# A change to a kernel

A Trainium2 kernel in Tile for eight cores. Each change is traced through the code before it is run; then its result is given, and at the end why.

## The inputs

From the reference program:

~~~python
kernel_name = 'mk_xattn_seq_d1_seqx_r4_64a91f'
~~~

The reference program's inputs, by name, type and shape, before any split over the cores:

~~~text
x: bfloat16 [16, 112, 320]
ctx_2048: bfloat16 [16, 375, 512]
fside_S_0: bfloat16 [112]
L0_xattn_W_q: bfloat16 [320, 320]
L0_xattn_W_k: bfloat16 [512, 320]
L0_xattn_W_v: bfloat16 [512, 320]
L0_xattn_W_k_ip: bfloat16 [512, 320]
L0_xattn_W_v_ip: bfloat16 [512, 320]
L0_xattn_W_out: bfloat16 [320, 320]
L0_xattn_b_out: bfloat16 [320]
~~~

## The kernel

This version passes the check below.

~~~python
from contextlib import ExitStack
from concourse import mybir
from concourse.libnrt import (
    PhysicalAddress,
    get_dma_mask_from_physical,
    logical_to_physical_core_id,
)
F32 = mybir.dt.float32
BF = mybir.dt.bfloat16
ACT = mybir.ActivationFunctionType
ALU = mybir.AluOpType
AX = mybir.AxisListType
ET = mybir.EngineType
S, C, E, H, DH, T, NIP = 112, 320, 512, 20, 16, 371, 4
TB = 124
NT = (124, 124, 123)
VW_ = 21
CH = 4
CW = CH * S
CS = (128, 128, 64)
LSC = 2.0 ** 20
GROUPS = [list(range(8))]
def input_shard_spec():
    b8 = ("core_a", "core_b", "hbm")
    return {"x": (b8, None, None), "ctx_2048": (b8, None, None)}
def kernel(tc, ins, outs):
    nc = tc.nc
    x, ctx, fside = ins["x"], ins["ctx_2048"], ins["fside_S_0"]
    W = {k: ins["L0_xattn_" + k] for k in ("W_q", "W_k", "W_v", "W_k_ip", "W_v_ip", "W_out", "b_out")}
    out = outs[0]
    PE, V, A, G, SP = nc.tensor, nc.vector, nc.scalar, nc.gpsimd, nc.sync
    with ExitStack() as st:
        sb = st.enter_context(tc.sbuf_pool(name="sb", bufs=1))
        ps_s = st.enter_context(tc.psum_pool(name="ps_s", bufs=3))
        ps_y = st.enter_context(tc.psum_pool(name="ps_y", bufs=2))
        ps_m = st.enter_context(tc.psum_pool(name="ps_m", bufs=2))
        ps_r = st.enter_context(tc.psum_pool(name="ps_r", bufs=1))
        def t(shape, dt, name):
            return sb.tile(shape, dt, name=name)
        def bank(kind, shape, dt=F32):
            return {"s": ps_s, "y": ps_y, "m": ps_m, "r": ps_r}[kind].tile(shape, dt, name=kind)
        cx = [t([TB, 3, E], BF, f"cx{b}") for b in range(2)]
        ip_sb = t([8, E], BF, "ip_sb")
        wk = t([128, 4, C], BF, "wk")
        wv = t([128, 4, C + 8], BF, "wv")
        wki = t([128, 4, C], BF, "wki")
        wvi = t([128, 4, C], BF, "wvi")
        wq = t([80, 4, C], BF, "wq")
        wo = t([128, 3, C], BF, "wo")
        x_sb = t([S, 2, C], BF, "x_sb")
        bb = t([1, C], BF, "bb")
        fs_b = t([S, 1], BF, "fs_b")
        fs = t([S, 1], F32, "fs")
        wz = t([128, 512], BF, "wz")
        ident = t([128, 128], BF, "ident")
        m8 = t([128, 8], F32, "m8")
        ones = t([128, 1], BF, "ones")
        onr = t([1, S], BF, "onr")
        NPT = 3
        PT = [t([TB, 3, CW + 16], BF, f"PT{i}") for i in range(NPT)]
        PR = [t([TB, 3, CW + 16], BF, f"PR{i}") for i in range(NPT)]
        kT = [t([128, 3, 3 * TB], BF, f"kT{b}") for b in range(2)]
        qb = [t([128, 3, 8, S], BF, f"qb{b}") for b in range(2)]
        va = [t([TB, 3, H, VW_], BF, f"va{b}") for b in range(2)]
        gat = [t([S, 7, C], BF, f"gat{b}") for b in range(2)]
        cT = [t([128, 4, 3 * TB], BF, f"cT{b}") for b in range(2)]
        U = [[t([TB, 3 * TB], BF, f"U{b}{i}") for i in range(3)] for b in range(2)]
        xT = t([80, 4, 2 * S], BF, "xT")
        qT = t([128, 3, 2 * S], BF, "qT")
        ipn = t([8, E], BF, "ipn")
        sq = t([8, E], F32, "sq")
        n2 = t([8, 1], F32, "n2")
        ipT = t([128, 4, 8], BF, "ipT")
        bdk = t([128, 3, 2, 8, 4], BF, "bdk")
        bdv = t([128, 3, 2, 8, 4], BF, "bdv")
        aip = t([S, 2, 80], F32, "aip")
        VWt = [t([80, C], BF, f"VW{b}") for b in range(2)]
        osb = [t([S, C], BF, f"osb{b}") for b in range(2)]
        oview = out.rearrange("(r b) s c -> b s r c", b=2)
        def w512(w):
            return w[:, :].rearrange("(k p) c -> p k c", p=128)
        R = {}
        def setup():
            cv = ctx[0, 0:372, :].rearrange("(p j) e -> p j e", j=3)
            SP.dma_start(out=cx[0][:, 0:2, :], in_=cv[:, 0:2, :])
            A.dma_start(out=x_sb[:, 0, :], in_=x[0, :, :])
            SP.dma_start(out=cx[0][:, 2, :], in_=cv[:, 2, :])
            A.dma_start(out=wq[:], in_=W["W_q"][:, :].rearrange("(k p) c -> p k c", p=80))
            A.preload_act_table_set("natural_log_exp_and_others")
            SP.dma_start(out=wk[:], in_=w512(W["W_k"]))
            SP.dma_start(out=wv[:, :, 0:C], in_=w512(W["W_v"]))
            SP.dma_start(out=cx[1][:], in_=ctx[1, 0:372, :].rearrange("(p j) e -> p j e", j=3))
            SP.dma_start(out=x_sb[:, 1, :], in_=x[1, :, :])
            SP.dma_start(out=wki[:], in_=w512(W["W_k_ip"]))
            SP.dma_start(out=wvi[:], in_=w512(W["W_v_ip"]))
            SP.dma_start(out=wo[:, 0:2, :], in_=W["W_out"][0:256, :].rearrange("(k p) c -> p k c", p=128))
            SP.dma_start(out=wo[0:64, 2, :], in_=W["W_out"][256:320, :])
            V.memset(wz[:], 0.0)
            pz = bank("y", [128, 512])
            for _ in range(6):
                PE.matmul(pz[:], lhsT=wz[:, 0:128], rhs=wz[:], start=True, stop=True)
            G.memset(ident[:], 1.0)
            G.affine_select(out=ident[:], in_=ident[:], pattern=[[-1, 128]], compare_op=ALU.is_equal,
                            fill=0.0, base=0, channel_multiplier=1)
            G.memset(m8[:], DH ** -0.5)
            G.affine_select(out=m8[:], in_=m8[:], pattern=[[-16, 8]], compare_op=ALU.is_ge,
                            fill=0.0, base=0, channel_multiplier=1)
            G.affine_select(out=m8[:], in_=m8[:], pattern=[[16, 8]], compare_op=ALU.is_ge,
                            fill=0.0, base=15, channel_multiplier=-1)
            for b in range(2):
                G.dma_start(out=ip_sb[4 * b:4 * b + 4, :], in_=ctx[b, 371:375, :])
            G.memset(ones[:], 1.0)
            G.memset(onr[:], 1.0)
            for i in range(NPT):
                G.memset(PT[i][:, :, CW:CW + 16], 0.0)
                G.memset(PR[i][:, :, CW:CW + 16], 0.0)
            for b in range(2):
                G.memset(va[b][:, :, :, 16:17], 1.0)
                G.memset(kT[b][64:128, 2, :], 0.0)
                G.memset(qb[b][64:128, 2, :, :], 0.0)
            G.dma_start(out=fs_b[:], in_=fside[:].unsqueeze(1))
            G.dma_start(out=bb[:], in_=W["b_out"][:].unsqueeze(0))
        def ctrans(b, kinds=("s", "s"), js=(0, 1, 2), pc=None):
            if pc is None:
                pc = [bank(kinds[i], [128, 2, 3 * TB], BF) for i in range(2)]
            for j in js:
                for k in range(4):
                    PE.transpose(pc[k // 2][:, k % 2, j * TB:(j + 1) * TB], cx[b][:, j, 128 * k:128 * (k + 1)], ident[0:TB, 0:TB])
            return pc
        def cevac(b, pc):
            V.tensor_copy(out=cT[b][:, 0:2, :], in_=pc[0][:])
            if b == 0:
                A.copy(out=cT[b][:, 2:4, :], in_=pc[1][:])
            else:
                V.tensor_copy(out=cT[b][:, 2:4, :], in_=pc[1][:])
        def xtrans(b, kind="m"):
            bs = slice(b * S, (b + 1) * S)
            px = bank(kind, [80, 4, S], BF)
            for k in range(4):
                PE.transpose(px[:, k, :], x_sb[:, b, 80 * k:80 * k + 80], ident[0:S, 0:S])
            V.tensor_copy(out=xT[:, :, bs], in_=px[:])
        def qproj(b, kind="m"):
            bs = slice(b * S, (b + 1) * S)
            pq = bank(kind, [128, 3, S])
            for i in range(3):
                for k in range(4):
                    PE.matmul(pq[0:CS[i], i, :], lhsT=wq[:, k, 128 * i:128 * i + CS[i]], rhs=xT[:, k, bs],
                              start=k == 0, stop=k == 3)
            return pq
        def qblk(b, i, pq):
            bs = slice(b * S, (b + 1) * S)
            n = CS[i]
            nh = n // 16
            eng, src = (V, pq[0:n, i, :]) if b == 0 else (G, qT[0:n, i, bs])
            eng.tensor_tensor(out=qb[b][0:n, i, 0:nh, :], in0=src.unsqueeze(1).broadcast_to([n, nh, S]),
                              in1=m8[0:n, 0:nh].unsqueeze(2).broadcast_to([n, nh, S]), op=ALU.mult)
        def qcopy(b, pq):
            bs = slice(b * S, (b + 1) * S)
            A.copy(out=qT[:, 0:2, bs], in_=pq[:, 0:2, :])
            A.copy(out=qT[0:64, 2, bs], in_=pq[0:64, 2, :])
        def kproj(b, i, kind="m"):
            pk = bank(kind, [128, 3 * TB])
            for k in range(4):
                PE.matmul(pk[0:CS[i]], lhsT=wk[:, k, 128 * i:128 * i + CS[i]], rhs=cT[b][:, k, :], start=k == 0, stop=k == 3)
            A.copy(out=kT[b][0:CS[i], i, :], in_=pk[0:CS[i]])
        def gram(b, i, kind="m"):
            pg = bank(kind, [TB, 3 * TB])
            for k in range(4):
                PE.matmul(pg[:, i * TB:], lhsT=cT[b][:, k, i * TB:(i + 1) * TB], rhs=cT[b][:, k, i * TB:], start=k == 0, stop=k == 3)
            V.tensor_copy(out=U[b][i][:, i * TB:(i + 1) * TB], in_=pg[:, i * TB:(i + 1) * TB])
            if i < 2:
                A.mul(out=U[b][i][:, (i + 1) * TB:], in_=pg[:, (i + 1) * TB:], mul=2.0)
        def vproj(b, j, kind="m"):
            pv = bank(kind, [TB, C + 8])
            for k in range(4):
                PE.matmul(pv[:], lhsT=cT[b][:, k, j * TB:(j + 1) * TB], rhs=wv[:, k, :], start=k == 0, stop=k == 3)
            A.copy(out=va[b][:, j, :, 0:16], in_=pv[:, 0:C].rearrange("p (h d) -> p h d", d=16))
            V.tensor_copy(out=va[b][:, j, :, 17:21], in_=pv[:, C + 4 * b:C + 4 * b + 4].unsqueeze(1).broadcast_to([TB, H, 4]))
        def ip_norm():
            V.tensor_tensor(out=sq[:], in0=ip_sb[:], in1=ip_sb[:], op=ALU.mult)
            V.tensor_reduce(out=n2[:], in_=sq[:], axis=AX.X, op=ALU.add)
            V.tensor_scalar(out=n2[:], in0=n2[:], scalar1=1e-24, scalar2=None, op0=ALU.max)
            A.activation(out=n2[:], in_=n2[:], func=ACT.Ln, scale=LSC)
            A.activation(out=n2[:], in_=n2[:], func=ACT.Exp, scale=-0.5)
            V.tensor_scalar(out=ipn[:], in0=ip_sb[:], scalar1=n2[:], scalar2=0.5 * LSC, op0=ALU.mult, op1=ALU.mult)
        def ip_trans(kind="m"):
            pt = bank(kind, [128, 8, 8], BF)
            for k in range(4):
                PE.transpose(pt[:, k, :], ip_sb[:, 128 * k:128 * (k + 1)], ident[0:8, 0:8])
                PE.transpose(pt[:, 4 + k, :], ipn[:, 128 * k:128 * (k + 1)], ident[0:8, 0:8])
            V.tensor_copy(out=wv[:, :, C:C + 8], in_=pt[:, 4:8, :])
            V.tensor_copy(out=ipT[:], in_=pt[:, 0:4, :])
        def ip_kv(wt, bd, kind="m"):
            pk = bank(kind, [128, 3, 2, 4])
            for i in range(3):
                for k in range(4):
                    PE.matmul(pk[0:CS[i], i], lhsT=wt[:, k, 128 * i:128 * i + CS[i]], rhs=ipT[:, k, :], start=k == 0, stop=k == 3)
            for i in range(3):
                n, nh = CS[i], CS[i] // 16
                for b in range(2):
                    V.tensor_tensor(out=bd[0:n, i, b, 0:nh, :], in0=pk[0:n, i, b, :].unsqueeze(1).broadcast_to([n, nh, 4]),
                                    in1=m8[0:n, 0:nh].unsqueeze(2).broadcast_to([n, nh, 4]), op=ALU.mult)
        def ip_score(b, kind="m"):
            pa = bank(kind, [S, 80])
            for i in range(3):
                n, nh = CS[i], CS[i] // 16
                PE.matmul(pa[:, 32 * i:32 * i + 4 * nh], lhsT=qT[0:n, i, b * S:(b + 1) * S], rhs=bdk[0:n, i, b, 0:nh, :], start=True, stop=True)
            V.tensor_copy(out=aip[:, b, :], in_=pa[:])
        def ip_vw(b, kind="m"):
            pw = bank(kind, [80, C])
            for i in range(3):
                n, nh = CS[i], CS[i] // 16
                PE.matmul(pw[32 * i:32 * i + 4 * nh, :], lhsT=bdv[0:n, i, b, 0:nh, :], rhs=wo[0:n, i, :], start=True, stop=True)
            A.mul(out=VWt[b][:], in_=pw[:], mul=DH ** 0.5)
        def scores(b, c, nb):
            i, half = c // 2, c % 2
            for j in range(3):
                s_ = bank("s", [128, 512])
                PE.matmul(s_[0:NT[j], 0:CW], lhsT=kT[b][:, i, j * TB:j * TB + NT[j]],
                          rhs=qb[b][:, i, 4 * half:4 * half + 4, :], start=True, stop=True)
                A.activation(out=PT[nb][0:NT[j], j, 0:CW], in_=s_[0:NT[j], 0:CW], func=ACT.Exp)
        def ymul(b, nb, j):
            P_, Q_ = PT[nb], PR[nb]
            y_ = bank("y", [128, 512])
            for i2 in range(j + 1):
                PE.matmul(y_[0:NT[j], 0:CW], lhsT=U[b][i2][0:NT[i2], j * TB:j * TB + NT[j]],
                          rhs=P_[0:NT[i2], i2, 0:CW], start=i2 == 0, stop=i2 == j)
            V.tensor_tensor(out=Q_[0:NT[j], j, 0:CW], in0=y_[0:NT[j], 0:CW], in1=P_[0:NT[j], j, 0:CW], op=ALU.mult)
        def pv_(b, c, nb):
            for hh in range(CH):
                h = CH * c + hh
                for j in range(3):
                    PE.matmul(R[b][:, h * VW_:(h + 1) * VW_], lhsT=PT[nb][0:NT[j], j, hh * S:hh * S + 128],
                              rhs=va[b][0:NT[j], j, h, :], start=j == 0, stop=j == 2)
        def presum(nb):
            Q_ = PR[nb]
            G.tensor_tensor(out=Q_[:, 0, 0:CW], in0=Q_[:, 0, 0:CW], in1=Q_[:, 1, 0:CW], op=ALU.add)
            G.tensor_tensor(out=Q_[0:NT[2], 0, 0:CW], in0=Q_[0:NT[2], 0, 0:CW], in1=Q_[0:NT[2], 2, 0:CW], op=ALU.add)
        def nsq(b, c, nb, js):
            for hh in range(CH):
                h = CH * c + hh
                for j in js:
                    PE.matmul(R[b][:, 420 + h:421 + h], lhsT=PR[nb][0:NT[j], j, hh * S:hh * S + 128],
                              rhs=ones[0:NT[j], :], start=j == 0, stop=j == js[-1])
        tl = [dict() for _ in range(2)]
        def tail_a(b):
            d, r = tl[b], R[b]
            rv = r[0:S, 0:420].rearrange("p (h w) -> p h w", w=VW_)
            rz = d["rz"] = t([S, H], F32, f"rz{b}")
            V.reciprocal(out=rz[:], in_=rv[:, :, 16])
            at = d["at"] = t([S, H, DH], BF, f"at{b}")
            V.tensor_tensor(out=at[:], in0=rv[:, :, 0:16], in1=rz[:].unsqueeze(2).broadcast_to([S, H, DH]), op=ALU.mult)
            rz2 = d["rz2"] = t([S, H], F32, f"rz2{b}")
            V.tensor_tensor(out=rz2[:], in0=rz[:], in1=rz[:], op=ALU.mult)
            gs = d["gs"] = t([S, H, 4], F32, f"gs{b}")
            V.tensor_tensor(out=gs[:], in0=rv[:, :, 17:21], in1=rz[:].unsqueeze(2).broadcast_to([S, H, 4]), op=ALU.mult)
        def tail_b(b):
            d, r = tl[b], R[b]
            w_ = d["w"] = t([S, H], F32, f"w{b}")
            V.tensor_tensor(out=w_[:], in0=r[0:S, 420:440], in1=d["rz2"][:], op=ALU.mult)
            V.tensor_scalar(out=w_[:], in0=w_[:], scalar1=1e-24, scalar2=None, op0=ALU.max)
            A.activation(out=w_[:], in_=w_[:], func=ACT.Ln, scale=LSC)
            A.activation(out=w_[:], in_=w_[:], func=ACT.Exp, scale=-0.5)
        def tail_at(b, kind="m"):
            d = tl[b]
            aT = d["aT"] = t([128, 3, S], BF, f"aT{b}")
            pa = bank(kind, [128, 3, S], BF)
            for i in range(3):
                PE.transpose(pa[0:CS[i], i, :], d["at"][:, 8 * i:8 * i + CS[i] // 16, :], ident[0:S, 0:S])
            A.copy(out=aT[:, 0:2, :], in_=pa[:, 0:2, :])
            A.copy(out=aT[0:64, 2, :], in_=pa[0:64, 2, :])
        def tail_c(b):
            d = tl[b]
            fu = d["fu"] = t([S, H, 4], F32, f"fu{b}")
            V.tensor_tensor(out=fu[:], in0=d["gs"][:], in1=d["w"][:].unsqueeze(2).broadcast_to([S, H, 4]), op=ALU.mult)
            V.tensor_tensor(out=fu[:], in0=fu[:], in1=aip[:, b, :].rearrange("p (h n) -> p h n", n=4), op=ALU.add)
            mx = d["mx"] = t([S, H], F32, f"mx{b}")
            V.tensor_reduce(out=mx[:], in_=fu[:], axis=AX.X, op=ALU.max)
            V.tensor_tensor(out=fu[:], in0=fu[:], in1=mx[:].unsqueeze(2).broadcast_to([S, H, 4]), op=ALU.subtract)
            A.activation(out=fu[:], in_=fu[:], func=ACT.Exp)
        def tail_d(b):
            d = tl[b]
            fu = d["fu"]
            sm = d["sm"] = t([S, H], F32, f"sm{b}")
            V.tensor_reduce(out=sm[:], in_=fu[:], axis=AX.X, op=ALU.add)
            V.reciprocal(out=sm[:], in_=sm[:])
            pb = d["pb"] = t([S, H, 4], BF, f"pb{b}")
            V.scalar_tensor_tensor(out=pb[:], in0=fu[:], scalar=fs[:], in1=sm[:].unsqueeze(2).broadcast_to([S, H, 4]),
                                   op0=ALU.mult, op1=ALU.mult)
        def tail_o(b, kind="m"):
            d = tl[b]
            po = d["po"] = bank(kind, [S, C])
            PE.matmul(po[:], lhsT=ident[0:S, 0:S], rhs=x_sb[:, b, :], start=True, stop=False)
            PE.matmul(po[:], lhsT=onr[:], rhs=bb[:], start=False, stop=False)
            for i in range(3):
                PE.matmul(po[:], lhsT=d["aT"][0:CS[i], i, :], rhs=wo[0:CS[i], i, :], start=False, stop=False)
        def tail_e(b, kind="m"):
            d = tl[b]
            po = d["po"]
            pp = bank(kind, [80, S], BF)
            PE.transpose(pp[:], d["pb"][:], ident[0:S, 0:S])
            pbT = t([80, S], BF, f"pbT{b}")
            V.tensor_copy(out=pbT[:], in_=pp[:])
            PE.matmul(po[:], lhsT=pbT[:], rhs=VWt[b][:], start=False, stop=True)
            V.tensor_copy(out=osb[b][:, 0:160], in_=po[:, 0:160])
            A.copy(out=osb[b][:, 160:320], in_=po[:, 160:320])
        def send(b):
            recv = cc.sems[b]
            for arm in tc.SwitchCoreId([ET.Pool]):
                base = arm.logical - arm.logical % 8
                rank = arm.logical % 8
                phys = [logical_to_physical_core_id(base + r, arm.node_id_4, trn_type="TRN2") for r in range(8)]
                assert phys[rank] == arm.pa.phys
                if rank == 0:
                    cc.wait_entry_barrier(synchronizes=[gat[b][:]])
                    n = sum(bin(get_dma_mask_from_physical(phys[r], phys[0])).count("1") for r in range(1, 8))
                    cc.wait_inc(recv, n, acquire=[gat[b][:]])
                else:
                    pa = PhysicalAddress.from_phys(phys[0], node_id=arm.node_id_4)
                    cc.remote_dma(gat[b][:, rank - 1, :], osb[b][:], remote_sem=recv, pid=pa.pnc, routing_id=pa.rid,
                                  dma_engine_mask=get_dma_mask_from_physical(phys[rank], phys[0]))
            SP.dma_start(out=oview[b][:, 0, :], in_=osb[b][:])
            SP.dma_start(out=oview[b][:, 1:8, :], in_=gat[b][:])
        with tc.manual_schedule(engines={ET.PE, ET.DVE, ET.Activation, ET.Pool, ET.SP}):
            setup()
            pc = ctrans(0, js=(0, 1))
            ctrans(0, js=(2,), pc=pc)
            cevac(0, pc)
            xtrans(0, "m")
            pq0 = qproj(0, "m")
            qblk(0, 0, pq0)
            gram(0, 0, "y")
            gram(0, 1, "y")
            kproj(0, 0, "r")
            scores(0, 0, 0)
            qblk(0, 1, pq0)
            gram(0, 2, "y")
            kproj(0, 1, "m")
            ip_norm()
            qblk(0, 2, pq0)
            qcopy(0, pq0)
            kproj(0, 2, "m")
            ip_trans("y")
            vproj(0, 0, "m")
            vproj(0, 1, "m")
            vproj(0, 2, "m")
            G.memset(gat[0][:], 0.0)
            G.memset(gat[1][:], 0.0)
            cc = st.enter_context(tc.collective(replica_groups=GROUPS, shared_outs=[g[:] for g in gat], sems=2))
            G.tensor_copy(out=fs[:], in_=fs_b[:])
            held = {}
            def f_ct1():
                held["pc"] = ctrans(1, ("m", "m"))
                cevac(1, held["pc"])
            def f_q1():
                xtrans(1)
                pq = qproj(1)
                qcopy(1, pq)
                for i in range(3):
                    qblk(1, i, None)
            fill = {
                0: [f_ct1, f_q1],
                1: [lambda: kproj(1, 0), lambda: kproj(1, 1), lambda: kproj(1, 2)],
                2: [lambda: gram(1, 0), lambda: gram(1, 1), lambda: gram(1, 2)],
                3: [lambda: vproj(1, 0), lambda: vproj(1, 1), lambda: vproj(1, 2)],
                4: [lambda: ip_kv(wki, bdk), lambda: ip_kv(wvi, bdv), lambda: ip_score(0)],
                5: [lambda: ip_vw(0), lambda: ip_score(1), lambda: ip_vw(1)],
            }
            seq = [(b, c) for b in range(2) for c in range(5)]
            for n, (b, c) in enumerate(seq):
                nb = n % NPT
                f = list(fill.get(n, []))
                def filler():
                    if f:
                        f.pop(0)()
                if c == 0:
                    R[b] = bank("r", [128, 512])
                if n + 1 < len(seq):
                    scores(*seq[n + 1], (n + 1) % NPT)
                ymul(b, nb, 0)
                filler()
                ymul(b, nb, 1)
                pv_(b, c, nb)
                filler()
                if n == 9:
                    tail_a(1)
                ymul(b, nb, 2)
                if c > 0:
                    nsq(b, c - 1, (n - 1) % NPT, (0,))
                if c < 4:
                    presum(nb)
                filler()
                while f:
                    filler()
                if n == 5:
                    tail_at(0)
                    tail_c(0)
                    tail_d(0)
                if n == 6:
                    tail_o(0)
                    tail_e(0)
                    send(0)
                if c == 4:
                    if b == 0:
                        tail_a(0)
                    else:
                        tail_at(1)
                        tail_o(1)
                    nsq(b, c, nb, (0, 1, 2))
                    tail_b(b)
            tail_c(1)
            tail_d(1)
            tail_e(1)
            send(1)
~~~

## The check

Each version is built for the chip and then run in the instruction-level simulator with its race detector on. The run must end, and the outputs must be finite and agree with the reference within bounds. A version can fail by a data race, a semaphore race, a deadlock, NaN or inf, wrong values, a read of memory that it has not written, or a refusal by the build. The simulator fills memory that was never written with NaN and refuses most reads of bytes that still belong to an earlier tile. Tile gives a tile its slot at its first write; tiles of one tag take their slots in the order in which the code first writes them, while other ready work may be reordered; a deadlock over slots is found when the kernel is built.

## Change 1, to the kernel above

~~~diff
--- before.py
+++ after.py
@@ -80,59 +80,58 @@
         def w512(w):
             return w[:, :].rearrange("(k p) c -> p k c", p=128)
         R = {}
+        held = {}
         def setup():
-            cv = ctx[0, 0:372, :].rearrange("(p j) e -> p j e", j=3)
-            SP.dma_start(out=cx[0][:, 0:2, :], in_=cv[:, 0:2, :])
+            cv = [ctx[b, 0:372, :].rearrange("(p j) e -> p j e", j=3) for b in range(2)]
+            SP.dma_start(out=cx[0][:, 0, :], in_=cv[0][:, 0, :])
             A.dma_start(out=x_sb[:, 0, :], in_=x[0, :, :])
-            SP.dma_start(out=cx[0][:, 2, :], in_=cv[:, 2, :])
-            A.dma_start(out=wq[:], in_=W["W_q"][:, :].rearrange("(k p) c -> p k c", p=80))
+            SP.dma_start(out=cx[0][:, 1, :], in_=cv[0][:, 1, :])
+            A.dma_start(out=cx[0][:, 2, :], in_=cv[0][:, 2, :])
+            SP.dma_start(out=wq[:], in_=W["W_q"][:, :].rearrange("(k p) c -> p k c", p=80))
+            SP.dma_start(out=wk[:], in_=w512(W["W_k"]))
             A.preload_act_table_set("natural_log_exp_and_others")
-            SP.dma_start(out=wk[:], in_=w512(W["W_k"]))
+            SP.dma_start(out=x_sb[:, 1, :], in_=x[1, :, :])
             SP.dma_start(out=wv[:, :, 0:C], in_=w512(W["W_v"]))
-            SP.dma_start(out=cx[1][:], in_=ctx[1, 0:372, :].rearrange("(p j) e -> p j e", j=3))
-            SP.dma_start(out=x_sb[:, 1, :], in_=x[1, :, :])
+            SP.dma_start(out=cx[1][:], in_=cv[1])
             SP.dma_start(out=wki[:], in_=w512(W["W_k_ip"]))
             SP.dma_start(out=wvi[:], in_=w512(W["W_v_ip"]))
             SP.dma_start(out=wo[:, 0:2, :], in_=W["W_out"][0:256, :].rearrange("(k p) c -> p k c", p=128))
             SP.dma_start(out=wo[0:64, 2, :], in_=W["W_out"][256:320, :])
             V.memset(wz[:], 0.0)
             pz = bank("y", [128, 512])
-            for _ in range(6):
+            for _ in range(4):
                 PE.matmul(pz[:], lhsT=wz[:, 0:128], rhs=wz[:], start=True, stop=True)
             G.memset(ident[:], 1.0)
             G.affine_select(out=ident[:], in_=ident[:], pattern=[[-1, 128]], compare_op=ALU.is_equal,
                             fill=0.0, base=0, channel_multiplier=1)
+            for b in range(2):
+                G.dma_start(out=ip_sb[4 * b:4 * b + 4, :], in_=ctx[b, 371:375, :])
             G.memset(m8[:], DH ** -0.5)
             G.affine_select(out=m8[:], in_=m8[:], pattern=[[-16, 8]], compare_op=ALU.is_ge,
                             fill=0.0, base=0, channel_multiplier=1)
             G.affine_select(out=m8[:], in_=m8[:], pattern=[[16, 8]], compare_op=ALU.is_ge,
                             fill=0.0, base=15, channel_multiplier=-1)
-            for b in range(2):
-                G.dma_start(out=ip_sb[4 * b:4 * b + 4, :], in_=ctx[b, 371:375, :])
-            G.memset(ones[:], 1.0)
-            G.memset(onr[:], 1.0)
+            G.dma_start(out=fs_b[:], in_=fside[:].unsqueeze(1))
+            G.dma_start(out=bb[:], in_=W["b_out"][:].unsqueeze(0))
             for i in range(NPT):
                 G.memset(PT[i][:, :, CW:CW + 16], 0.0)
                 G.memset(PR[i][:, :, CW:CW + 16], 0.0)
             for b in range(2):
                 G.memset(va[b][:, :, :, 16:17], 1.0)
                 G.memset(kT[b][64:128, 2, :], 0.0)
-                G.memset(qb[b][64:128, 2, :, :], 0.0)
-            G.dma_start(out=fs_b[:], in_=fside[:].unsqueeze(1))
-            G.dma_start(out=bb[:], in_=W["b_out"][:].unsqueeze(0))
-        def ctrans(b, kinds=("s", "s"), js=(0, 1, 2), pc=None):
-            if pc is None:
-                pc = [bank(kinds[i], [128, 2, 3 * TB], BF) for i in range(2)]
+                G.memset(qb[b][64:128, 2, :, :].bitcast(F32), 0.0)
+            G.memset(ones[:], 1.0)
+            G.memset(onr[:], 1.0)
+            G.memset(gat[0][:].bitcast(F32), 0.0)
+            G.memset(gat[1][:].bitcast(F32), 0.0)
+            held["cc"] = st.enter_context(tc.collective(replica_groups=GROUPS, shared_outs=[g[:] for g in gat], sems=2))
+            G.tensor_copy(out=fs[:], in_=fs_b[:])
+        def ctr_half(b, pc, half, js=(0, 1, 2)):
             for j in js:
-                for k in range(4):
-                    PE.transpose(pc[k // 2][:, k % 2, j * TB:(j + 1) * TB], cx[b][:, j, 128 * k:128 * (k + 1)], ident[0:TB, 0:TB])
-            return pc
-        def cevac(b, pc):
-            V.tensor_copy(out=cT[b][:, 0:2, :], in_=pc[0][:])
-            if b == 0:
-                A.copy(out=cT[b][:, 2:4, :], in_=pc[1][:])
-            else:
-                V.tensor_copy(out=cT[b][:, 2:4, :], in_=pc[1][:])
+                for k in (2 * half, 2 * half + 1):
+                    PE.transpose(pc[half][:, k % 2, j * TB:(j + 1) * TB], cx[b][:, j, 128 * k:128 * (k + 1)], ident[0:TB, 0:TB])
+        def cev(b, pc, half, eng):
+            (V.tensor_copy if eng is V else A.copy)(out=cT[b][:, 2 * half:2 * half + 2, :], in_=pc[half][:])
         def xtrans(b, kind="m"):
             bs = slice(b * S, (b + 1) * S)
             px = bank(kind, [80, 4, S], BF)
@@ -146,18 +145,14 @@
                 for k in range(4):
                     PE.matmul(pq[0:CS[i], i, :], lhsT=wq[:, k, 128 * i:128 * i + CS[i]], rhs=xT[:, k, bs],
                               start=k == 0, stop=k == 3)
-            return pq
-        def qblk(b, i, pq):
+            A.copy(out=qT[:, 0:2, bs], in_=pq[:, 0:2, :])
+            A.copy(out=qT[0:64, 2, bs], in_=pq[0:64, 2, :])
+        def qblk(b, i, eng, h0=0, h1=8):
             bs = slice(b * S, (b + 1) * S)
             n = CS[i]
-            nh = n // 16
-            eng, src = (V, pq[0:n, i, :]) if b == 0 else (G, qT[0:n, i, bs])
-            eng.tensor_tensor(out=qb[b][0:n, i, 0:nh, :], in0=src.unsqueeze(1).broadcast_to([n, nh, S]),
-                              in1=m8[0:n, 0:nh].unsqueeze(2).broadcast_to([n, nh, S]), op=ALU.mult)
-        def qcopy(b, pq):
-            bs = slice(b * S, (b + 1) * S)
-            A.copy(out=qT[:, 0:2, bs], in_=pq[:, 0:2, :])
-            A.copy(out=qT[0:64, 2, bs], in_=pq[0:64, 2, :])
+            h1 = min(h1, n // 16)
+            eng.tensor_tensor(out=qb[b][0:n, i, h0:h1, :], in0=qT[0:n, i, bs].unsqueeze(1).broadcast_to([n, h1 - h0, S]),
+                              in1=m8[0:n, h0:h1].unsqueeze(2).broadcast_to([n, h1 - h0, S]), op=ALU.mult)
         def kproj(b, i, kind="m"):
             pk = bank(kind, [128, 3 * TB])
             for k in range(4):
@@ -212,13 +207,12 @@
                 n, nh = CS[i], CS[i] // 16
                 PE.matmul(pw[32 * i:32 * i + 4 * nh, :], lhsT=bdv[0:n, i, b, 0:nh, :], rhs=wo[0:n, i, :], start=True, stop=True)
             A.mul(out=VWt[b][:], in_=pw[:], mul=DH ** 0.5)
-        def scores(b, c, nb):
+        def score(b, c, nb, j):
             i, half = c // 2, c % 2
-            for j in range(3):
-                s_ = bank("s", [128, 512])
-                PE.matmul(s_[0:NT[j], 0:CW], lhsT=kT[b][:, i, j * TB:j * TB + NT[j]],
-                          rhs=qb[b][:, i, 4 * half:4 * half + 4, :], start=True, stop=True)
-                A.activation(out=PT[nb][0:NT[j], j, 0:CW], in_=s_[0:NT[j], 0:CW], func=ACT.Exp)
+            s_ = bank("s", [128, 512])
+            PE.matmul(s_[0:NT[j], 0:CW], lhsT=kT[b][:, i, j * TB:j * TB + NT[j]],
+                      rhs=qb[b][:, i, 4 * half:4 * half + 4, :], start=True, stop=True)
+            A.activation(out=PT[nb][0:NT[j], j, 0:CW], in_=s_[0:NT[j], 0:CW], func=ACT.Exp)
         def ymul(b, nb, j):
             P_, Q_ = PT[nb], PR[nb]
             y_ = bank("y", [128, 512])
@@ -243,22 +237,24 @@
                     PE.matmul(R[b][:, 420 + h:421 + h], lhsT=PR[nb][0:NT[j], j, hh * S:hh * S + 128],
                               rhs=ones[0:NT[j], :], start=j == 0, stop=j == js[-1])
         tl = [dict() for _ in range(2)]
+        def rview(b):
+            return R[b][0:S, 0:420].rearrange("p (h w) -> p h w", w=VW_)
+        def tail_z(b):
+            d, rv = tl[b], rview(b)
+            ez = d["ez"] = t([S, H], F32, f"ez{b}")
+            zc = d["zc"] = t([S, H, 5], F32, f"zc{b}")
+            V.tensor_copy(out=zc[:], in_=rv[:, :, 16:21])
+            V.scalar_tensor_tensor(out=ez[:], in0=zc[:, :, 0], scalar=1e-24, in1=zc[:, :, 0], op0=ALU.mult, op1=ALU.mult)
         def tail_a(b):
-            d, r = tl[b], R[b]
-            rv = r[0:S, 0:420].rearrange("p (h w) -> p h w", w=VW_)
+            d, rv = tl[b], rview(b)
             rz = d["rz"] = t([S, H], F32, f"rz{b}")
-            V.reciprocal(out=rz[:], in_=rv[:, :, 16])
+            V.reciprocal(out=rz[:], in_=d["zc"][:, :, 0])
             at = d["at"] = t([S, H, DH], BF, f"at{b}")
             V.tensor_tensor(out=at[:], in0=rv[:, :, 0:16], in1=rz[:].unsqueeze(2).broadcast_to([S, H, DH]), op=ALU.mult)
-            rz2 = d["rz2"] = t([S, H], F32, f"rz2{b}")
-            V.tensor_tensor(out=rz2[:], in0=rz[:], in1=rz[:], op=ALU.mult)
-            gs = d["gs"] = t([S, H, 4], F32, f"gs{b}")
-            V.tensor_tensor(out=gs[:], in0=rv[:, :, 17:21], in1=rz[:].unsqueeze(2).broadcast_to([S, H, 4]), op=ALU.mult)
         def tail_b(b):
             d, r = tl[b], R[b]
             w_ = d["w"] = t([S, H], F32, f"w{b}")
-            V.tensor_tensor(out=w_[:], in0=r[0:S, 420:440], in1=d["rz2"][:], op=ALU.mult)
-            V.tensor_scalar(out=w_[:], in0=w_[:], scalar1=1e-24, scalar2=None, op0=ALU.max)
+            V.tensor_tensor(out=w_[:], in0=r[0:S, 420:440], in1=d["ez"][:], op=ALU.max)
             A.activation(out=w_[:], in_=w_[:], func=ACT.Ln, scale=LSC)
             A.activation(out=w_[:], in_=w_[:], func=ACT.Exp, scale=-0.5)
         def tail_at(b, kind="m"):
@@ -272,7 +268,7 @@
         def tail_c(b):
             d = tl[b]
             fu = d["fu"] = t([S, H, 4], F32, f"fu{b}")
-            V.tensor_tensor(out=fu[:], in0=d["gs"][:], in1=d["w"][:].unsqueeze(2).broadcast_to([S, H, 4]), op=ALU.mult)
+            V.tensor_tensor(out=fu[:], in0=d["zc"][:, :, 1:5], in1=d["w"][:].unsqueeze(2).broadcast_to([S, H, 4]), op=ALU.mult)
             V.tensor_tensor(out=fu[:], in0=fu[:], in1=aip[:, b, :].rearrange("p (h n) -> p h n", n=4), op=ALU.add)
             mx = d["mx"] = t([S, H], F32, f"mx{b}")
             V.tensor_reduce(out=mx[:], in_=fu[:], axis=AX.X, op=ALU.max)
@@ -302,9 +298,9 @@
             pbT = t([80, S], BF, f"pbT{b}")
             V.tensor_copy(out=pbT[:], in_=pp[:])
             PE.matmul(po[:], lhsT=pbT[:], rhs=VWt[b][:], start=False, stop=True)
-            V.tensor_copy(out=osb[b][:, 0:160], in_=po[:, 0:160])
-            A.copy(out=osb[b][:, 160:320], in_=po[:, 160:320])
+            V.tensor_copy(out=osb[b][:], in_=po[:])
         def send(b):
+            cc = held["cc"]
             recv = cc.sems[b]
             for arm in tc.SwitchCoreId([ET.Pool]):
                 base = arm.logical - arm.logical % 8
@@ -323,48 +319,50 @@
             SP.dma_start(out=oview[b][:, 1:8, :], in_=gat[b][:])
         with tc.manual_schedule(engines={ET.PE, ET.DVE, ET.Activation, ET.Pool, ET.SP}):
             setup()
-            pc = ctrans(0, js=(0, 1))
-            ctrans(0, js=(2,), pc=pc)
-            cevac(0, pc)
+            pc0 = [bank("s", [128, 2, 3 * TB], BF) for _ in range(2)]
             xtrans(0, "m")
-            pq0 = qproj(0, "m")
-            qblk(0, 0, pq0)
+            ctr_half(0, pc0, 0)
+            cev(0, pc0, 0, V)
+            ctr_half(0, pc0, 1)
+            ip_norm()
+            cev(0, pc0, 1, A)
+            qproj(0, "m")
+            qblk(0, 0, V, 0, 4)
             gram(0, 0, "y")
+            kproj(0, 0, "r")
             gram(0, 1, "y")
-            kproj(0, 0, "r")
-            scores(0, 0, 0)
-            qblk(0, 1, pq0)
-            gram(0, 2, "y")
-            kproj(0, 1, "m")
-            ip_norm()
-            qblk(0, 2, pq0)
-            qcopy(0, pq0)
-            kproj(0, 2, "m")
-            ip_trans("y")
+            ip_trans("m")
+            gram(0, 2, "s")
+            for j in range(3):
+                score(0, 0, 0, j)
+            xtrans(1, "m")
+            qproj(1, "y")
+            for i in range(3):
+                qblk(1, i, G)
             vproj(0, 0, "m")
-            vproj(0, 1, "m")
+            vproj(0, 1, "y")
             vproj(0, 2, "m")
-            G.memset(gat[0][:], 0.0)
-            G.memset(gat[1][:], 0.0)
-            cc = st.enter_context(tc.collective(replica_groups=GROUPS, shared_outs=[g[:] for g in gat], sems=2))
-            G.tensor_copy(out=fs[:], in_=fs_b[:])
-            held = {}
-            def f_ct1():
-                held["pc"] = ctrans(1, ("m", "m"))
-                cevac(1, held["pc"])
-            def f_q1():
-                xtrans(1)
-                pq = qproj(1)
-                qcopy(1, pq)
-                for i in range(3):
-                    qblk(1, i, None)
+            qblk(0, 0, V, 4, 8)
+            def f_ct1(half):
+                if half == 0:
+                    held["pc"] = [bank("m", [128, 2, 3 * TB], BF) for i in range(2)]
+                ctr_half(1, held["pc"], half)
+                cev(1, held["pc"], half, (V, A)[half])
             fill = {
-                0: [f_ct1, f_q1],
-                1: [lambda: kproj(1, 0), lambda: kproj(1, 1), lambda: kproj(1, 2)],
-                2: [lambda: gram(1, 0), lambda: gram(1, 1), lambda: gram(1, 2)],
-                3: [lambda: vproj(1, 0), lambda: vproj(1, 1), lambda: vproj(1, 2)],
-                4: [lambda: ip_kv(wki, bdk), lambda: ip_kv(wvi, bdv), lambda: ip_score(0)],
-                5: [lambda: ip_vw(0), lambda: ip_score(1), lambda: ip_vw(1)],
+                0: [lambda: kproj(0, 1), lambda: (qblk(0, 1, V), qblk(0, 2, V))],
+                1: [lambda: f_ct1(0), lambda: f_ct1(1), lambda: kproj(0, 2)],
+                2: [lambda: kproj(1, 0), lambda: gram(1, 0)],
+                3: [lambda: gram(1, 1), lambda: gram(1, 2), lambda: vproj(1, 0)],
+                4: [lambda: vproj(1, 1), lambda: vproj(1, 2)],
+                5: [lambda: kproj(1, 1), lambda: ip_kv(wki, bdk)],
+                6: [lambda: ip_score(0), lambda: ip_kv(wvi, bdv), lambda: kproj(1, 2)],
+                7: [lambda: ip_vw(0), lambda: ip_score(1)],
+                8: [lambda: ip_vw(1)],
+            }
+            tails = {
+                6: lambda: (tail_at(0), tail_c(0), tail_d(0)),
+                7: lambda: tail_o(0),
+                8: lambda: (tail_e(0), send(0)),
             }
             seq = [(b, c) for b in range(2) for c in range(5)]
             for n, (b, c) in enumerate(seq):
@@ -373,37 +371,35 @@
                 def filler():
                     if f:
                         f.pop(0)()
+                def nxt(j):
+                    if n + 1 < len(seq):
+                        score(*seq[n + 1], (n + 1) % NPT, j)
                 if c == 0:
                     R[b] = bank("r", [128, 512])
-                if n + 1 < len(seq):
-                    scores(*seq[n + 1], (n + 1) % NPT)
                 ymul(b, nb, 0)
+                nxt(0)
                 filler()
                 ymul(b, nb, 1)
+                nxt(1)
+                nxt(2)
                 pv_(b, c, nb)
                 filler()
                 if n == 9:
-                    tail_a(1)
+                    tail_z(1)
                 ymul(b, nb, 2)
                 if c > 0:
                     nsq(b, c - 1, (n - 1) % NPT, (0,))
                 if c < 4:
                     presum(nb)
-                filler()
                 while f:
                     filler()
-                if n == 5:
-                    tail_at(0)
-                    tail_c(0)
-                    tail_d(0)
-                if n == 6:
-                    tail_o(0)
-                    tail_e(0)
-                    send(0)
+                if n in tails:
+                    tails[n]()
                 if c == 4:
                     if b == 0:
-                        tail_a(0)
-                    else:
+                        tail_z(0)
+                    tail_a(b)
+                    if b == 1:
                         tail_at(1)
                         tail_o(1)
                     nsq(b, c, nb, (0, 1, 2))
~~~

### Trace

1. The diff, in order.
- `held` moves ahead of `setup`.
- Setup: cx[0] arrives in three DMAs and the queues are reshuffled; 4 warm-up matmuls; the Pool memsets are reordered, with `bitcast(F32)` on qb and gat; the gat memsets, the collective and the fs copy move in.
- `ctrans`/`cevac` become `ctr_half`/`cev`, one PSUM tile per half.
- `qproj` copies to qT itself; `qblk` reads qT and takes a head range.
- `scores` becomes `score`, one j each.
- `tail_z` adds ez and zc; rz2 and gs go; `tail_b` and `tail_c` change algebra.
- osb is written by one Vector copy.
- The prologue, `fill`, `tails` and the loop order change; tags s, y, m serve different callers.

2. Setup loads. The three cx[0] pieces cover j=0,1,2, each [124,512]. `cv[1]` is [124,3,512], the shape of cx[1]. wq, wk, wv, x_sb, wki, wvi, wo, bb, fs_b and ip_sb are each still loaded once. `ones`, `onr` and the pads are written before the loop. Nothing loses its writer.

3. Bitcast memsets. qb[b][64:128,2,:,:] is [64,8,112] bf16, starting at element 1792 of the row, byte 3584, a multiple of 4; as fp32 it is [64,8,56]. gat is [112,7,320], as fp32 [112,7,160]. Both last dimensions are contiguous and even, and zero has the same bytes. Rows 0:64 of qb i=2 are written by `qblk` for heads 0:4 only. Who reads heads 4:8? Only i=2, half=1, which would be c=5; c stops at 4.

4. Collective. Both gat memsets stand before `tc.collective(... shared_outs ...)`, as before. `held["cc"]` is set during `setup()` and read in `send`. The old `held = {}` is gone, so nothing wipes it.

5. Context transposes. `xtrans(0)` uses an m bank. pc0 takes two s banks, each 2*372*2 = 1488 bytes. Half 0 fills k=0,1 for all j, half 1 k=2,3; cT[0:2] and cT[2:4] are evacuated whole. Offsets of 124 bf16 are 248 bytes, word aligned with an even run, which meets the Trainium skill's PSUM page condition for 2-byte transposes. For b=1 `f_ct1(0)` makes both m tiles and `f_ct1(1)` first writes the second; neither half needs the other, and `kproj(0,2)` comes after both copies.

6. Prologue queue cycle? Vector: xT copy, cev half 0, norm square/reduce/max, ipn, qblk heads 0:4, U copies, wv/ipT, U2, xT1, va copies, qblk heads 4:8. Scalar: Ln, Exp, cev half 1, qT copies, U multiple, kT, U multiple, three exps, qT1, va copies. Ln needs Vector's n2, ipn needs Exp; Exp waits for nothing behind it. qblk waits on qT, which waits on PE's qproj, which needs xT and cT-independent wq. PE emits the producers in that same order. `ip_trans` precedes `vproj`, so wv columns 320:328 exist. No cycle appears.

7. qblk operands. qT bf16 and m8 fp32 are both in SBUF at partition 0, on Vector or Pool, and the output is SBUF. First call 0:4, last prologue call 4:8, others clamp to min(8, n//16): 8 for i=1, 4 for i=2. Pool no longer has any PSUM operand to worry about, since qT is used.

8. Are score inputs ready in program order? Score (0,0) needs heads 0:4 and kT i=0: both earlier. n=0 scores c=1, heads 4:8: earlier. n=1 scores c=2, i=1: kproj(0,1) and qblk(0,1) run in n=0. n=3 scores c=4, i=2: kproj(0,2) in n=1, qblk(0,2) in n=0. n=4 scores (1,0): kproj(1,0) in n=2. n=6 scores (1,2): kproj(1,1) in n=5. n=8 scores (1,4): kproj(1,2) in n=6. For n=5, U[1] is complete in n=3 and va[1] in n=4. All precede.

9. Ring buffers. Score n+1 writes PT[(n+1)%3], last used at n-2. PR[(n-1)%3] is read by nsq in n and next written at n+2. At n=9: PT[0], PR[0], and PR[2] for nsq of 8. Slices reach 336+128 = 464, the padded width.

10. IP and tail readiness. bdk n=5, ip_score(0) first filler of n=6, tail_c(0) at the end of n=6. bdv n=6, VWt[0] n=7, tail_e(0) n=8. ip_score(1) n=7, VWt[1] n=8, tail_c(1) after the loop. aip receives columns 0:32, 32:64, 64:80 complete.

11. Algebra. Let z be column 16, g columns 17:21, q the quadratic sum. Old: (g/z)·(2^20·max(q/z², 1e-24))^-0.5. New: g·(2^20·max(q, 1e-24·z²))^-0.5. With z>0 they are equal. With z near 371, 1e-24·z² is about 1.4e-19, a normal fp32. zc[:, :, 0] is z and 1:5 is g. `tail_z` precedes `tail_a` and `tail_b` for both b. The max takes one PSUM input (R) and one SBUF input (ez), within the one-PSUM-input rule of the Trainium skill's PSUM page.

12. R bank. kproj(0,0,"r") is evacuated before R[0]'s first write in n=0. R[0]'s readers, tail_z, tail_a and tail_b, all stand in n=4, before R[1]'s first write in n=5. At n=9 tail_z reads after pv_, and nsq writes afterwards into the same tile; Tile's tracking orders same-bank accesses of two engines.

13. A slot cycle in m? `tail_o(0)` in n=7 writes po and leaves its group open. n=8 then calls `ip_vw(1)` (m), then `tail_e(0)` with pp (m). Two slots: po holds one, pw the other. pp would deadlock if slots went in strict rotation, because po is freed only after a matmul that needs pbT from pp. Slots come from a free pool at first write, and pw's only reader is `A.mul(out=VWt[1])`, earlier in the Scalar stream and independent of pp. pp gets pw's slot. The open po group sits alone in its bank, so no other start clears its bits. At b=1, po and pp are adjacent.

14. s and y slots: pc0 twice, gram(0,2), then scores, each freed by one exp. y: pz, gram, gram, qproj(1), vproj, ymul; each has its readers issued before the reuse.

15. Pool stall. On rank 0 `send(0)` waits for the peers. It now stands in n=8 after presum(8), and n=9 has no presum, so only `send(1)` follows. Peers depend on rank 0 only through the entry barrier, signalled from setup. osb is written whole by Vector before either reader. No cycle.

16. Space: zc and ez (400+80 bytes) replace gs and rz2 (320+80) per b; growth is negligible.

17. Weighing: no step finds a certain fault. The riskiest new access is pp's m slot while po stays open, closed by `A.mul(out=VWt[b][:], in_=pw[:], ...)` freeing the other slot from a free pool. The bitcast memsets come next, closed by even contiguous rows. The forecast is a pass, with a small residue on a slot deadlock at the build.

Verdict before the run: it passes the check (chance of passing: 84 in 100).

### Result

The version passed the check.

## Why change 1 passed

A near version deadlocked:

~~~text
concourse.bass_interp.DeadlockException: Deadlock detected!
Tile r_640 (needed by I-663, InstMatmult from kernel.py::227) is waiting for a slot of tag 'r' (without tag= or offset=, a tile's tag is its name) of pool 'ps_r' (bufs=1); all of that tag's slots are held by r_349.
If the tiles on a line above must be live at the same time, raise bufs= for their tag or give some of them another tag.
Core 0, ins I-664, InstMatmult from kernel.py::227 deadlocked waiting for instruction I-663, InstMatmult from kernel.py::227 to start in instruction I-664
[cut]
~~~

From that version to this one:

~~~diff
--- before.py
+++ after.py
@@ -243,11 +243,11 @@
             d, rv = tl[b], rview(b)
             ez = d["ez"] = t([S, H], F32, f"ez{b}")
-            zc = d["zc"] = t([S, H], F32, f"zc{b}")
-            V.tensor_copy(out=zc[:], in_=rv[:, :, 16])
-            V.scalar_tensor_tensor(out=ez[:], in0=zc[:], scalar=1e-24, in1=zc[:], op0=ALU.mult, op1=ALU.mult)
+            zc = d["zc"] = t([S, H, 5], F32, f"zc{b}")
+            V.tensor_copy(out=zc[:], in_=rv[:, :, 16:21])
+            V.scalar_tensor_tensor(out=ez[:], in0=zc[:, :, 0], scalar=1e-24, in1=zc[:, :, 0], op0=ALU.mult, op1=ALU.mult)
         def tail_a(b):
             d, rv = tl[b], rview(b)
             rz = d["rz"] = t([S, H], F32, f"rz{b}")
-            V.reciprocal(out=rz[:], in_=d["zc"][:])
+            V.reciprocal(out=rz[:], in_=d["zc"][:, :, 0])
             at = d["at"] = t([S, H, DH], BF, f"at{b}")
             V.tensor_tensor(out=at[:], in0=rv[:, :, 0:16], in1=rz[:].unsqueeze(2).broadcast_to([S, H, DH]), op=ALU.mult)
@@ -269,5 +269,5 @@
             d = tl[b]
             fu = d["fu"] = t([S, H, 4], F32, f"fu{b}")
-            V.tensor_tensor(out=fu[:], in0=rview(b)[:, :, 17:21], in1=d["w"][:].unsqueeze(2).broadcast_to([S, H, 4]), op=ALU.mult)
+            V.tensor_tensor(out=fu[:], in0=d["zc"][:, :, 1:5], in1=d["w"][:].unsqueeze(2).broadcast_to([S, H, 4]), op=ALU.mult)
             V.tensor_tensor(out=fu[:], in0=fu[:], in1=aip[:, b, :].rearrange("p (h n) -> p h n", n=4), op=ALU.add)
             mx = d["mx"] = t([S, H], F32, f"mx{b}")
@@ -280,7 +280,8 @@
             sm = d["sm"] = t([S, H], F32, f"sm{b}")
             V.tensor_reduce(out=sm[:], in_=fu[:], axis=AX.X, op=ALU.add)
+            V.reciprocal(out=sm[:], in_=sm[:])
             pb = d["pb"] = t([S, H, 4], BF, f"pb{b}")
             V.scalar_tensor_tensor(out=pb[:], in0=fu[:], scalar=fs[:], in1=sm[:].unsqueeze(2).broadcast_to([S, H, 4]),
-                                   op0=ALU.mult, op1=ALU.divide)
+                                   op0=ALU.mult, op1=ALU.mult)
         def tail_o(b, kind="m"):
             d = tl[b]
~~~

The change holds at the single bank of `ps_r` (`bufs=1`). `R[b] = bank("r", [128, 512])` is drawn again in trip n=5, and `pv_(1, 0, ...)` is its first write, so every read of R[0] must be able to finish before that write.

`tail_c(0)` runs only at the end of n=6. The protecting lines are `V.tensor_copy(out=zc[:], in_=rv[:, :, 16:21])` in `tail_z`, run in n=4, and `in0=d["zc"][:, :, 1:5]` in `tail_c`. R[0]'s remaining readers, `tail_a` and `tail_b`, also stand in n=4.

The near version copied only column 16 and read `rview(b)[:, :, 17:21]` in `tail_c`. Its message names tile r_640, needed by matmul I-663, waiting while r_349 holds the only slot, with I-664 stuck behind it on the same engine.

The message is cut, so the closing edge is likely this. The late Vector read stands behind Vector products such as that of `ymul(b, nb, 2)` in n=5. The matmuls of that product follow the blocked `pv_` on PE. The slot rule comes from the message and `bufs=1`; the queue positions come from the code.

On a chip. No chip run of this version is shown, and a pass in the simulator leaves that open.

The trace in hindsight. Step 12 decided it, with step 11's note that `tail_c` takes 1:5 from zc: all reads of R[0] end in n=4, before the write in n=5.

Step 7 is false in "Pool no longer has any PSUM operand": the earlier code already gave Pool `qT[0:n, i, bs]`, in SBUF.

Step 15 is false in so far as "send(0) waits for the peers" includes the receive count: here `cc.wait_inc` holds no engine, and later accesses of `gat[b]` wait for it.

The pass settles step 13's doubt: the build found a slot for pp while po was open.

To carry over. When a tail is moved later past the next draw of a `bufs=1` PSUM tag, list every read of the old tile and check that each one, or a copy to SBUF that replaces it, comes before the new tile's first write.
